# A change to a kernel

A Trainium2 kernel in raw Bass. Each change is traced through the code before it is run; then its result is given, and at the end why.

## The inputs

From the reference program:

~~~python
kernel_name = 'mk_rec_standalone_d1_rec_r8_a6d737'
_drawn_inputs = setup_inputs
def setup_inputs(seed: int=0):
    np.random.seed(seed)
    _w = jnp.asarray
    def _rec_inputs():
        import jax
        import jax.numpy as jnp
        _rk = jax.random.key(seed)
        r_x = -0.000112629 + 1.00026 * jax.random.normal(jax.random.fold_in(_rk, 1), (1024, 50, 300), jnp.float32)
        r_label_embedding = -1.64977e-06 + 0.999867 * jax.random.normal(jax.random.fold_in(_rk, 2), (1024, 200, 300), jnp.float32)
        return (r_x, r_label_embedding)
    r_x, r_label_embedding = _rec_inputs()
    def _L0_rec_setup():
        import jax, jax.numpy as jnp
        import numpy as np
        E, U, C, T, N, B, K = (300, 300, 4, 8, 50, 512, 200)
        P = E * (E - 1) // 2
        PAD = jnp.float32(-2 ** 32 + 1)
        def _attn_pool(x, mask, w_a, b_a, w_b):
            score = jnp.exp((x @ w_a + b_a) @ w_b)
            score = jnp.where(mask == 0, PAD, score)
            p = jax.nn.softmax(score, axis=1)
            return jnp.einsum('bne,bn->be', x, p[..., 0])
        key = jax.random.key(seed)
        ks = jax.random.split(key, 20)
        s = 0.02
        return {'x': jax.random.normal(ks[0], (B, N, E), jnp.float32), 'label_embedding': jax.random.normal(ks[1], (B, K, U), jnp.float32), 'w1': jax.random.normal(ks[2], (E, T), jnp.float32) * s, 'b1': jnp.zeros((T,), jnp.float32), 'w2': jax.random.normal(ks[3], (T, 1), jnp.float32) * s, 'w3': jax.random.normal(ks[4], (E, T), jnp.float32) * s, 'b3': jnp.zeros((T,), jnp.float32), 'w4': jax.random.normal(ks[5], (T, 1), jnp.float32) * s, 'w5': jax.random.normal(ks[6], (2 * E, E), jnp.float32) * s, 'b5': jnp.zeros((E,), jnp.float32), 'w6': jax.random.normal(ks[7], (E, E), jnp.float32) * s, 'b6': jnp.zeros((E,), jnp.float32), 'w7': jax.random.normal(ks[8], (P, E), jnp.float32) * s, 'b7': jnp.zeros((E,), jnp.float32), 'w8': jax.random.normal(ks[9], (2 * E, U), jnp.float32) * s, 'b8': jnp.zeros((U,), jnp.float32), 'v': jax.random.uniform(ks[10], (E, C), jnp.float32)}
    _L0_rec_all = _L0_rec_setup()
    _L0_rec_in = {k: v for k, v in _L0_rec_all.items() if k in ('w1', 'b1', 'w2', 'w3', 'b3', 'w4', 'w5', 'b5', 'w6', 'b6', 'w7', 'b7', 'w8', 'b8', 'v')}
    del _L0_rec_all
    return {'r_x': r_x, 'r_label_embedding': r_label_embedding, 'L0_rec_w1': _L0_rec_in['w1'], 'L0_rec_b1': _L0_rec_in['b1'], 'L0_rec_w2': _L0_rec_in['w2'], 'L0_rec_w3': _L0_rec_in['w3'], 'L0_rec_b3': _L0_rec_in['b3'], 'L0_rec_w4': _L0_rec_in['w4'], 'L0_rec_w5': _L0_rec_in['w5'], 'L0_rec_b5': _L0_rec_in['b5'], 'L0_rec_w6': _L0_rec_in['w6'], 'L0_rec_b6': _L0_rec_in['b6'], 'L0_rec_w7': _L0_rec_in['w7'], 'L0_rec_b7': _L0_rec_in['b7'], 'L0_rec_w8': _L0_rec_in['w8'], 'L0_rec_b8': _L0_rec_in['b8'], 'L0_rec_v': _L0_rec_in['v']}
def setup_inputs(seed=0):
    import zlib
    import numpy as np
    out = dict(_drawn_inputs(seed))
    spreads = {'L0_rec_b1': (0.0, 0.8),
     'L0_rec_b3': (0.0, 0.8),
     'L0_rec_b5': (0.0, 0.1),
     'L0_rec_b6': (0.0, 0.1),
     'L0_rec_b7': (0.0, 0.1),
     'L0_rec_b8': (0.0, 0.1)}
    factors = {'L0_rec_w1': 8.0, 'L0_rec_w2': 8.0, 'L0_rec_w3': 8.0, 'L0_rec_w4': 8.0}
    for name, (base, spread) in spreads.items():
        noise = np.random.default_rng([zlib.crc32(name.encode()), seed]).standard_normal(out[name].shape)
        drawn = base * np.exp(spread * noise) if base else spread * noise
        out[name] = jnp.asarray(drawn.astype(out[name].dtype))
    for name, factor in factors.items():
        out[name] = (out[name] * factor).astype(out[name].dtype)
    return out
~~~

## The kernel

This version passes the check below. Parts that the changes do not touch are left out, as marked.

~~~python
from contextlib import ExitStack
import concourse.bass as bass
import numpy as np
from concourse import mybir
F32 = mybir.dt.float32
U32 = mybir.dt.uint32
BF16 = mybir.dt.bfloat16
ALU = mybir.AluOpType
ACT = mybir.ActivationFunctionType
AX = mybir.AxisListType
P = 128
# ... lines 12 to 31 stand in the diff
    for n in CUSTOM:
        units.append(("own", buf, 0, n))
        buf += 2
# ... lines 35 to 53 stand in the diff
    for i in range(7):
        q = p % REST
        tiles.append((2 * P + q, 2 * P + (q + 3 * i + 1 + p // REST) % REST))
    left, right = np.full(P, -1), np.full(P, -1)
# ... lines 58 to 61 left out
    left[28:50], right[28:50] = 2 * P + np.arange(22), 2 * P + np.arange(22) + 22
    tiles.append((left, right))
    return np.array([t[0] for t in tiles]), np.array([t[1] for t in tiles])
# ... lines 65 to 70 stand in the diff
    B, N, _ = x.shape
    K = label.shape[1]
    HID = w24.shape[0]
    VC = vleft.shape[1] // NT
    CHUNKS = [(c * P, min(P, E - c * P)) for c in range((E + P - 1) // P)]
    NCH = len(CHUNKS)
    NBT = B // P
    GB = 2
    G = NBT // GB
# ... lines 80 to 103 stand in the diff
    NWB = (NU + WUNITS - 1) // WUNITS
# ... lines 105 to 126 stand in the diff
        wts = sb("wts", [P, TT, 2, UB])
        out8 = sb("out8", [P, 2 * GB, E])
        score = sb("score", [P, GB, K])
        w5sb = sb("w5sb", [P, 2 * NCH, E])
        w6sb = sb("w6sb", [P, NCH, E])
        w8sb = sb("w8sb", [P, 2 * NCH, E])
        ubc = sb("ubc", [P, 2, E + 1])
        onehot = sb("onehot", [P, UB])
        both = sb("both", [P, 2, UB])
# ... lines 136 to 141 left out
        bcol = sb("bcol", [P, 3, NCH])
        gcol = sb("gcol", [P, NT])
        small = sb("small", [P, 3, 2, 3 * TT + 3 * PARTS])
        junk = sb("junk", [P, 2, 2, E], BF16)
        absjunk = sb("absjunk", [P, 2, E], BF16)
        absum = sb("absum", [P, 3, TT])
# ... lines 148 to 163 stand in the diff
        v_in = sem("v_in")
        w_in = sem("w_in")
        consts = sem("consts")
        vconsts = sem("vconsts")
        set_mm = sem("set_mm")
        u_ready = sem("u_ready")
        g_ready = sem("g_ready")
# ... lines 171 to 176 stand in the diff
        exp_done = sem("exp_done")
        link = sem("link")
        max_done = sem("max_done")
        prob_raw = sem("prob_raw")
        den_done = sem("den_done")
        wts_done = sem("wts_done")
        x_used = sem("x_used")
        pool_out = sem("pool_out")
# ... lines 185 to 190 stand in the diff
        w7_ready = sem("w7_ready")
        f7_out = sem("f7_out")
        out8_ready = sem("out8_ready")
        l_used = sem("l_used")
        out_stored = [sem(f"out_stored{k}") for k in range(2)]
        dots = [small[:, k, :, 0:TT] for k in range(3)]
        expo = [small[:, k, :, TT:2 * TT] for k in range(3)]
        prob = [small[:, k, :, 2 * TT:3 * TT] for k in range(3)]
        maxi = [small[:, k, :, 3 * TT:3 * TT + PARTS] for k in range(3)]
# ... lines 200 to 250 stand in the diff
        def _(sp):
            def rows_in(dst, src, s):
# ... lines 253 to 292 stand in the diff
                        sp.dma_start(tiles[r0:r1, j0:j0 + ni, :], src).then_inc(s, 16)
                else:
# ... lines 295 to 311 stand in the diff
            rows_in(w8sb[:, 0:NCH], w8[0:E, :], w_in)
            rows_in(w8sb[:, NCH:2 * NCH], w8[E:2 * E, :], w_in)
            sp.dma_start(brow[:], b8.rearrange("(o e) -> o e", o=1)).then_inc(w_in, 16)
            sp.dma_start(bcol[:].rearrange("p k c -> p (k c)"), bcols).then_inc(w_in, 16)
            for ph in range(-1, G + 1):
# ... lines 317 to 328 stand in the diff
                                s_load(n)
                    l0 = max(0, ph - 1) * GB * LC
                    for n in range(l0 + labels_by(ph, u - 1) // LR, l0 + labels_by(ph, u) // LR):
                        if n + LSLOTS < NBT * LC:
# ... lines 333 to 341 stand in the diff
        def _(pool):
            ki = [0]
            def step(ins):
                ki[0] += 1
                ins.then_inc(consts, 1)
                pool.wait_ge(consts, ki[0])
            step(nc.gpsimd.memset(ident[:], 0.0))
# ... lines 349 to 375 stand in the diff
        @block.tensor
        def _(pe):
            ops = [0]
            def side_bank():
                ops[0] += 1
                if ops[0] > 2:
                    pe.wait_ge(side_ev, ops[0] - 2)
                return side[(ops[0] - 1) % 2]
            def turn(src):
                dst = side_bank()
                for c, (o, n) in enumerate(CHUNKS):
                    mm = pe.transpose(dst[0:n, c * P:(c + 1) * P], src[:, o:o + n], ident[:])
                mm.then_inc(side_mm, 1)
            def pool_rows(s):
                if s >= 2:
                    pe.wait_ge(pool_out, s - 1)
                pe.wait_ge(wts_done, 2 * (s + 1))
                dst = pooled[s % 2]
                for t in range(T):
                    for j in range(PARTS):
                        c = next(c for c in range(XCH) if CHUNK[c][0] == j and CHUNK[c][1] <= t < CHUNK[c][2])
                        pe.matmul(dst[j * M:(j + 1) * M, 0:E], wts[:, j * T + t].rearrange("p h b -> p (h b)"),
                                  xring[:, (s * XCH + c) % XSLOTS, t - CHUNK[c][1], :], start=(t == 0), stop=(t == T - 1))
                for j in range(PARTS):
# ... lines 400 to 421 stand in the diff
                _, _, j0, n = UNITS[u]
                k = g * NU + u
                if u == 0 and g >= 2:
                    pe.wait_ge(f7_out, (g - 1) * GB)
                pe.wait_ge(c_ready, k + 1)
                pe.wait_ge(w7_ready, k + 1)
                first = UNIT_TILE[u - u % WUNITS]
                for j in range(n):
                    t = UNIT_TILE[u] + j
                    rows = P if t < NT - 1 else LAST_ROWS
                    w = wring[0:rows, (g * NWB + u // WUNITS) % WSLOTS, (t - first) * E:(t - first + 1) * E]
                    for b in range(GB):
                        lhs = cring[0:rows, k % CSLOTS, (j0 + j) * L + b * P:(j0 + j) * L + (b + 1) * P]
                        mm = pe.matmul(acc[(g * GB + b) % 4][:, 0:E], lhs, w, start=(t == 0), stop=(t == NT - 1))
                mm.then_inc(c_used, 1)
            def last_layer(m):
                dst, b = side_bank(), m % GB
                pe.matmul(dst[:, 0:E], ones[:], brow[:], start=True, stop=False)
                for c, (_, n) in enumerate(CHUNKS):
                    pe.matmul(dst[:, 0:E], f6T[0:n, c, b * P:(b + 1) * P], w8sb[0:n, c, :], start=False, stop=False)
                for c, (_, n) in enumerate(CHUNKS):
                    mm = pe.matmul(dst[:, 0:E], f7T[0:n, b, c, :], w8sb[0:n, NCH + c, :],
# ... lines 444 to 467 stand in the diff
                            turn(flat7[:, b, :])
                    if ph >= 1 and u == OUT8:
                        pe.wait_ge(side_ev, ops[0])
# ... lines 471 to 475 left out
        def _(act):
            ops = [0]
            def side_bank():
                ops[0] += 1
                act.wait_ge(side_mm, ops[0])
                return side[(ops[0] - 1) % 2]
            def cp(dst, src):
                return nc.scalar.activation(dst, src, ACT.Copy)
            def biased(dst, src, col):
                return nc.scalar.activation(dst, src, ACT.Identity, bias=col)
            def absolute(s, q):
                c, t, _ = ROWS[2 * q]
# ... lines 488 to 494 stand in the diff
                                     accum_out=absum[:, s % 3, at:at + 1]).then_inc(abs_done, 1)
            def exps(s):
                act.wait_ge(dots_done, TT * (s + 1))
                for hd in range(2):
                    ins = nc.scalar.activation(expo[s % 3][:, hd, :], dots[s % 3][:, hd, :], ACT.Exp,
                                               bias=ubc[:, hd, E:E + 1])
                ins.then_inc(exp_done, 1)
            def softexp(s):
                k = s % 3
                act.wait_ge(max_done, s + 1)
                nc.scalar.activation(prob[k], expo[k], ACT.Exp).then_inc(prob_raw, 1)
            def pools_out(s):
                act.wait_ge(den_done, 2 * (s + 1))
# ... lines 508 to 524 stand in the diff
                    biased(f6T[0:n, c, :], src[0:n, 0:L], bcol[0:n, 1, c:c + 1]).then_inc(side_ev, 1)
            def f7_turned(b):
                src = side_bank()
                for c, (_, n) in enumerate(CHUNKS):
                    ins = biased(f7T[0:n, b, c, :], src[0:n, c * P:(c + 1) * P], bcol[0:n, 2, c:c + 1])
                ins.then_inc(side_ev, 1)
            def w7_load(n):
                g, k = n // NWB, n % NWB
                a, z = UNIT_TILE[k * WUNITS] * E, UNIT_TILE[min((k + 1) * WUNITS, NU)] * E
                if n >= WSLOTS:
                    before = n - WSLOTS
                    act.wait_ge(c_used, before // NWB * NU + min((before % NWB + 1) * WUNITS, NU))
                act.dma_start(wring[:, n % WSLOTS, 0:z - a], w7p[:, a:z]).then_inc(w7_in[n % WSLOTS], 16)
            def w7_scale(k):
# ... lines 539 to 543 left out
                for t in range(UNIT_TILE[u], UNIT_TILE[u + 1]):
                    w = wring[:, n % WSLOTS, (t - first) * E:(t - first + 1) * E]
                    ins = nc.scalar.activation(w, w, ACT.Copy, scale=gcol[:, t:t + 1])
                ins.then_inc(w7_ready, 1)
# ... lines 548 to 550 left out
            for ph in range(-1, G + 1):
# ... lines 552 to 555 left out
                    for k in range(AHEAD):
                        w7_scale(k)
# ... lines 558 to 580 stand in the diff
                            m = (ph - 1) * GB + b
                            cp(flat7[:, b, :], acc[m % 4][:, 0:E]).then_inc(f7_out, 1)
# ... lines 583 to 585 left out
                    if ph >= 1 and u == OUT8_OUT:
                        for b in range(GB):
                            m = (ph - 1) * GB + b
                            src = side_bank()
                            if m >= 2 * GB:
                                act.wait_ge(l_used, (m - 2 * GB + 1) * LC)
                            cp(out8[:, m % (2 * GB), :], src[:, 0:E]).then_inc(side_ev, 1)
                            act.wait_ge(side_ev, ops[0])
                            act.sem_inc(out8_ready, 1)
                    if 0 <= ph < G and u == F6_OUT:
# ... lines 596 to 602 stand in the diff
            nc.vector.tensor_copy(w2bc[:], w2sb[:].unsqueeze(2).to_broadcast([HID, 2, P])).then_inc(vconsts, 1)
            for hd in range(2):
# ... lines 605 to 611 left out
            dve.wait_ge(consts, 2)
            nc.vector.tensor_reduce(onehot[:], ident[:].rearrange("p (u f) -> p u f", f=FOLD), AX.X,
# ... lines 614 to 628 stand in the diff
                ins = nc.vector.scalar_tensor_tensor(
                    out=junk[:, k % 2, r % 2, :], in0=xring[:, n % XSLOTS, t - CHUNK[c][1], :], scalar=1.0,
                    in1=ubc[:, hd, 0:E], op0=ALU.mult, op1=ALU.mult, accum_out=dots[s % 3][:, hd, at:at + 1])
                if r % 2 == 1:
                    ins.then_inc(dots_done, 1)
            LINKS = 3 + 2 * len(ROUNDS)
            def linked(ins, n, j):
                ins.then_inc(link, 1)
# ... lines 637 to 639 left out
            def maxima(n):
                k = n % 3
                dve.wait_ge(exp_done, n + 1)
                dve.wait_ge(abs_done, (n + 1) * TT)
                linked(nc.vector.tensor_scalar(masked[:, k, :], absum[:, k, :], 0.0, None, ALU.is_equal), n, 1)
                carry()
                for hd in range(2):
                    ins = nc.vector.copy_predicated(expo[k][:, hd, :], masked[:, k, :].bitcast(U32),
                                                    padv[:].to_broadcast([P, TT]))
                linked(ins, n, 2)
                linked(nc.vector.tensor_reduce(maxi[k], by_part(expo[k]), AX.X, ALU.max), n, 3)
                carry()
                for i, d in enumerate(ROUNDS):
                    linked(nc.vector.stream_shuffle(maxo[k], maxi[k], [q ^ d for q in range(32)]), n, 4 + 2 * i)
                    linked(nc.vector.tensor_tensor(maxi[k], maxi[k], maxo[k], ALU.max), n, 5 + 2 * i)
                nc.vector.tensor_tensor(by_part(expo[k]), by_part(expo[k]),
                                        maxi[k].unsqueeze(3).to_broadcast([P, 2, PARTS, T]),
                                        ALU.subtract).then_inc(max_done, 1)
            def weights(n):
                k = n % 3
                dve.wait_ge(prob_raw, n + 1)
                if n >= 1:
                    dve.wait_ge(x_used, n)
                nc.vector.tensor_tensor(
                    wts[:], prob[k].rearrange("p h t -> p t h").unsqueeze(3).to_broadcast([P, TT, 2, UB]),
                    onehot[:].unsqueeze(1).unsqueeze(1).to_broadcast([P, TT, 2, UB]), ALU.mult).then_inc(wts_done, 1)
                nc.vector.tensor_reduce(part[k], by_part(prob[k]), AX.X, ALU.add).then_inc(wts_done, 1)
            def denominators(n):
                dve.wait_ge(x_used, n + 1)
                nc.vector.scalar_tensor_tensor(
                    out=denjunk[:], in0=pooled[n % 2][:, E:E + 2], scalar=1.0, in1=headmask[:], op0=ALU.mult,
                    op1=ALU.mult, accum_out=den[:, n % 2, 0:1]).then_inc(den_done, 1)
                dve.wait_ge(den_done, 2 * n + 1)
                nc.vector.reciprocal(den[:, n % 2, 1:2], den[:, n % 2, 0:1]).then_inc(den_done, 1)
            def products(g, u):
                left, buf, j0, n = UNITS[u]
# ... lines 676 to 682 stand in the diff
                if k >= CSLOTS:
                    dve.wait_ge(c_used, k - CSLOTS + 1)
                cut = lambda a: a[0:rows, j0 * L:(j0 + n) * L].rearrange("p (j l) -> p j l", l=L)
# ... lines 686 to 696 stand in the diff
            def label_row(m, q):
                n, r = m * LC + q // LR, q % LR
                if q == 0:
                    dve.wait_ge(out8_ready, m + 1)
                    if m >= GB:
                        dve.wait_ge(out_stored[m % GB], 16 * (m // GB))
                if r == 0:
                    dve.wait_ge(l_in[n % LSLOTS], 16 * (n // LSLOTS + 1))
                row_in = lring[:, n % LSLOTS, r, :]
                ins = nc.vector.scalar_tensor_tensor(
                    out=row_in, in0=row_in, scalar=1.0, in1=out8[:, m % (2 * GB), :], op0=ALU.mult, op1=ALU.mult,
                    accum_out=score[:, m % GB, q:q + 1])
                if r == LR - 1:
                    ins.then_inc(l_used, 1)
            for ph in range(-1, G + 1):
                for u in range(last_step(ph)):
# ... lines 713 to 727 stand in the diff
    given = {name: np.asarray(a) for name, a in inputs.items()}
    par = lambda name: given["L0_rec_" + name]
    left, right = tile_rows()
# ... lines 731 to 734 left out
    def by_row(a, index):
        taken = a[np.where(full, index, 0)]
        taken[~full] = 0
        return np.ascontiguousarray(taken.transpose(1, 0, 2).reshape(P, -1))
    def cols(b):
# ... lines 740 to 747 stand in the diff
        "w5": par("w5"),
        "w6": par("w6"),
# ... lines 750 to 758 left out
    args = [nc.dram_tensor(name, a.shape, mybir.dt.from_np(a.dtype), kind="ExternalInput").ap()
            for name, a in arrays.items()]
    users, labels = given["r_label_embedding"].shape[:2]
    args.append(nc.dram_tensor("scores", (users, labels), F32, kind="ExternalOutput").ap())
# ... lines 763 to 765 left out
~~~

## The check

Each version is built for the chip and then run in the instruction-level simulator with its race detector on. The run must end, and the outputs must be finite and agree with the reference within bounds. A version can fail by a data race, a semaphore race, a deadlock, NaN or inf, wrong values, a read of memory that it has not written, or a refusal by the build. The simulator fills memory that was never written with NaN and refuses most reads of bytes that still belong to an earlier tile. The race detector takes semaphore waits and drains, with what follows from them, as order. Queue order serves between TensorE's matmuls and transposes, except in the row-tile case below; on another engine it does not order a compute instruction's write after an earlier compute instruction's read, whatever the distance. It also counts as data races, when nothing orders them, two engines on one PSUM bank and 32-partition quadrant, reads included; two matmuls from different row tiles of one tiling mode into one bank and quadrant; and two Pool instructions in which different Q7 cores both read or both write the same 16 partitions, the cores being counted from each operand's start partition. A wait on an engine's compute instruction covers its earlier compute instructions. Most reads of SBUF or PSUM bytes last written under another tensor's name are refused, padding included.

## Change 1, to the kernel above

~~~diff
--- before.py
+++ after.py
@@ -12,20 +12,32 @@
 E = 300
 PAD = float(-2 ** 32 + 1)
 REST = E - 2 * P
+FOLD = 4
 QUAD = 4
 CUSTOM = (4, 4, 1)
+NA, NB, ND = 8, 8, 3
+LEFTS = ("A32", "A64", "B32", "B64", "B96", "C")
 def unit_table():
     units, buf = [], 0
-    for k in range(16):
+    for k in range(NA):
         first = 1 if k == 0 else 0
         units.append(("A", buf, first, QUAD - first))
         units.append(("B", buf, 0, QUAD))
+        if k == 0:
+            units.append(("A32", buf, 0, 1))
+        units.append(("A64", buf, first, QUAD - first))
+        for left in ("B32", "B64", "B96", "C"):
+            units.append((left, buf, 0, QUAD))
         buf += 1
-    for k in range(16):
-        units.append(("B", buf, 0, QUAD if k < 15 else QUAD - 1))
-        units.append(("A", buf, 0, QUAD))
+    for k in range(NB):
+        first = 1 if k == 0 else 0
+        units.append(("B", buf, first, QUAD - first))
+        if k == 0:
+            units.append(("B32", buf, 0, 1))
+        units.append(("B64", buf, first, QUAD - first))
+        units.append(("C", buf, 0, QUAD))
         buf += 1
-    for k in range(11):
+    for k in range(ND):
         units.append(("A", buf, 0, QUAD))
         units.append(("B", buf, 0, QUAD))
         buf += 1
@@ -35,19 +47,21 @@
     return units, buf
 def tile_rows():
     p = np.arange(P)
-    base = {"A": p, "B": P + p}
+    base = {"A": p, "B": P + p, "C": 2 * P + p % 32}
+    for name in LEFTS[:-1]:
+        base[name] = "AB".index(name[0]) * P + (p + int(name[1:])) % P
     units, _ = unit_table()
     tiles = []
     for left, buf, j0, n in units:
         for j in range(j0, j0 + n):
             if left == "own":
                 break
-            if buf < 16:
+            if buf < NA:
                 right = (p + QUAD * buf + j) % P
-            elif buf < 32:
-                right = P + (p + QUAD * (buf - 16) + j + 1) % P
+            elif buf < NA + NB:
+                right = P + (p + QUAD * (buf - NA) + j) % P
             else:
-                right = 2 * P + (p + QUAD * (buf - 32) + j) % REST
+                right = 2 * P + 32 + (p + QUAD * (buf - NA - NB) + j) % 12
             tiles.append((base[left], right))
     half = np.concatenate([np.arange(64), P + np.arange(64)])
     tiles.append((half, half + 64))
@@ -65,6 +79,8 @@
 LAST_ROWS = 50
 UNITS, BUFS = unit_table()
 NU = len(UNITS)
+OWN = NA + NB + ND
+LAST_USE = [max(k for k, u in enumerate(UNITS) if u[1] == b or u[0] == "own" and u[1] == b - 1) for b in range(BUFS)]
 NT = sum(u[3] for u in UNITS)
 UNIT_TILE = [sum(u[3] for u in UNITS[:k]) for k in range(NU + 1)]
 def rec_kernel(nc, x, label, w13, w24, w5, w6, w8, bcols, b8, w7p, vleft, vright, out):
@@ -80,24 +96,24 @@
     L = GB * P
     NS = 2 * NBT
     GS = 2 * GB
-    FOLD = 4
     UB = P // FOLD
     M = 2 * UB
     PARTS = P // 2 // UB
-    TM, LEFT = N // FOLD, N % FOLD
-    T = TM + 1
+    T = N // FOLD
     TT = PARTS * T
     CUTS = [(0, T)] if T <= 7 else [(0, 7), (7, T)]
     CHUNK = [(j, t0, t1) for j in range(PARTS) for t0, t1 in CUTS]
     XT = max(t1 - t0 for _, t0, t1 in CHUNK)
     XCH = len(CHUNK)
     XROWS = 2 * TT
-    XSLOTS = 6
+    XSLOTS = 9
+    HALVES = [GS] + [NS - GS] + [0] * (G - 1)
+    FIRST = [sum(HALVES[:k]) for k in range(len(HALVES))]
     ROUNDS = [1 << k for k in range(FOLD.bit_length() - 1)]
     LR = 5
     LC = K // LR
-    LSLOTS = 5
-    SSLOTS = 3
+    LSLOTS = 13
+    SSLOTS = 2
     CSLOTS = 4
     WSLOTS = 3
     WUNITS = 2
@@ -105,22 +121,24 @@
     AHEAD = 2
     WCOLS = WUNITS * QUAD * E
     HEAD_ROWS = 8
-    X_UNTIL = 68
-    LABEL_FROM = 8
+    X_UNTIL = 75
+    LABEL_FROM = 11
     ctx = ExitStack()
     with ctx:
         def sb(name, shape, dt=F32):
             return ctx.enter_context(nc.sbuf_tensor(name, shape, dt))
         def sem(name):
             return ctx.enter_context(nc.semaphore(name))
-        xring = sb("xring", [P, XSLOTS, XT, E])
-        lring = sb("lring", [P, LSLOTS, LR, E])
+        stream = sb("stream", [P, max(XSLOTS * XT, LSLOTS * LR) * E])
+        xring = stream[:, 0:XSLOTS * XT * E].rearrange("p (k t e) -> p k t e", k=XSLOTS, t=XT)
+        lring = stream[:, 0:LSLOTS * LR * E].rearrange("p (k r e) -> p k r e", k=LSLOTS, r=LR)
         wring = sb("wring", [P, WSLOTS, WCOLS])
         sring = sb("sring", [P, SSLOTS, QUAD * L])
         cring = sb("cring", [P, CSLOTS, QUAD * L])
-        hT = sb("hT", [P, 2, NCH, L])
+        hT = sb("hT", [P, G, NCH, L])
+        lefts = sb("lefts", [P, len(LEFTS), L])
         f6T = sb("f6T", [P, NCH, L])
-        poolT = sb("poolT", [P, NCH, 2, L])
+        poolT = sb("poolT", [P, 2, NCH, 2, P // 2])
         flat = sb("flat", [P, 2, E])
         flat7 = sb("flat7", [P, GB, E])
         f7T = sb("f7T", [P, GB, NCH, P])
@@ -148,16 +166,19 @@
         masked = sb("masked", [P, 3, TT])
         padv = sb("padv", [P, 1])
         tick = sb("tick", [P, 1])
-        w1T = sb("w1T", [HID, 2, E + 1])
+        w1T = cring[0:HID, 0, 0:2 * E + 2].rearrange("p (k e) -> p k e", k=2)
         w2sb = sb("w2sb", [HID, 2])
         w2bc = sb("w2bc", [HID, 2, P])
         scratch = wring[:].rearrange("p s c -> p (s c)")
         vl, vr, vp = (scratch[:, k * NT * VC:(k + 1) * NT * VC] for k in range(3))
-        A_ROWS, B_ROWS = P + 64, P + 65
-        C_ROWS = P + REST - 1
-        hrows = [nc.dram_tensor(f"hrows{k}", [A_ROWS + B_ROWS + C_ROWS, L], F32, kind="Internal").ap()
-                 for k in range(2)]
+        A_ROWS, B_ROWS = P + 64, P + 96
+        C_ROWS, D_ROWS = P + REST - 1, P + 11
+        hrows = [nc.dram_tensor(f"hrows{k}", [A_ROWS + B_ROWS + C_ROWS + D_ROWS, L], F32, kind="Internal").ap()
+                 for k in range(G)]
         A0, B0, C0 = 0, A_ROWS, A_ROWS + B_ROWS
+        D0 = C0 + C_ROWS
+        STORES = 2 + -(-C_ROWS // REST) + -(-D_ROWS // 12)
+        LEFT_LOADS = 9
         bank = [ctx.enter_context(nc.psum_tensor(f"bank{k}", [P, 512], F32)) for k in range(8)]
         acc, pooled, side = bank[0:4], bank[4:6], bank[6:8]
         setup_in = sem("setup_in")
@@ -171,6 +192,7 @@
         x_in = [sem(f"x_in{k}") for k in range(XSLOTS)]
         l_in = [sem(f"l_in{k}") for k in range(LSLOTS)]
         s_in = [sem(f"s_in{k}") for k in range(SSLOTS)]
+        left_in = sem("left_in")
         w7_in = [sem(f"w7_in{k}") for k in range(WSLOTS)]
         dots_done = sem("dots_done")
         abs_done = sem("abs_done")
@@ -185,6 +207,7 @@
         side_mm = sem("side_mm")
         side_ev = sem("side_ev")
         h_ready = sem("h_ready")
+        a_stored = sem("a_stored")
         h_stored = sem("h_stored")
         c_ready = sem("c_ready")
         c_used = sem("c_used")
@@ -200,51 +223,41 @@
         maxo = [small[:, k, :, 3 * TT + PARTS:3 * TT + 2 * PARTS] for k in range(3)]
         part = [small[:, k, :, 3 * TT + 2 * PARTS:3 * TT + 3 * PARTS] for k in range(3)]
         by_part = lambda a: a.rearrange("p h (j t) -> p h j t", t=T)
-        x_v = x.rearrange("(s b) n e -> s b n e", b=UB)
+        x_v = x.rearrange("(s b) (f t) e -> s (b f) t e", b=UB, f=FOLD)
         label_v = label.rearrange("(m p) (c r) e -> m p c r e", p=P, r=LR)
         out_v = out.rearrange("(m p) k -> m p k", p=P)
         TAIL_STEPS = GB * LC
         ROWS = [(c, t, hd) for c, (_, t0, t1) in enumerate(CHUNK) for t in range(t0, t1) for hd in range(2)]
-        def x_landed(n):
-            loads = lambda m: 1 + LEFT if CHUNK[m % XCH][2] == T else 1
-            return 16 * sum(loads(m) for m in range(n % XSLOTS, n + 1, XSLOTS))
         def x_rows_by(ph, u):
             if ph == -1:
-                return min((u + 1) * HEAD_ROWS, GS * XROWS)
-            if ph >= G - 1:
+                return min((u + 1) * HEAD_ROWS, HALVES[0] * XROWS)
+            if ph == G:
                 return 0
-            return GS * XROWS * min(u + 1, X_UNTIL) // X_UNTIL
-        x_row_counts = [x_rows_by(0, u) - (x_rows_by(0, u - 1) if u else 0) for u in range(NU)]
-        def label_level(with_x):
-            rows = [x_row_counts[u] if with_x else 0 for u in range(NU)]
-            level = 0.0
-            while sum(max(0.0, level - rows[u]) for u in range(LABEL_FROM, NU)) < GB * K:
-                level += 0.01
-            share = [max(0.0, level - rows[u]) if u >= LABEL_FROM else 0.0 for u in range(NU)]
-            return [min(GB * K, int(sum(share[:u + 1]) + 0.5)) for u in range(NU - 1)] + [GB * K]
-        label_done = {True: label_level(True), False: label_level(False)}
+            return HALVES[ph + 1] * XROWS * min(u + 1, X_UNTIL) // X_UNTIL
         def labels_by(ph, u):
             if ph < 1 or u < 0:
                 return 0
-            return min((u + 1) * LR, GB * K) if ph == G else label_done[ph < G - 1][u]
+            if ph == G:
+                return min((u + 1) * LR, GB * K)
+            return GB * K * max(0, u + 1 - LABEL_FROM) // (NU - LABEL_FROM)
         def x_end(ph, s):
             u = 0
             while x_rows_by(ph, u) < (s + 1) * XROWS:
                 u += 1
             return u
         def after_half(ph, u, head, late):
-            if ph >= G - 1:
+            if ph == G:
                 return []
             back = head if ph == -1 else late
-            return [s for s in range(GS) if x_end(ph, s) + back == u]
+            return [FIRST[ph + 1] + s for s in range(HALVES[ph + 1]) if x_end(ph, s) + back == u]
         def last_step(ph):
-            return {-1: x_end(-1, GS - 1) + 7, G: TAIL_STEPS}.get(ph, NU)
+            return {-1: x_end(-1, GS - 1) + 8, G: TAIL_STEPS}.get(ph, NU)
         EXP, SOFT, MAX, WEIGH = (0, 0), (1, 1), (1, 1), (2, 2)
-        POOL, DEN, POOL_OUT = (2, 3), (3, 4), (3, 4)
-        TURN, TURN_OUT = (4, 5), (4, 6)
-        MIX, MIX_OUT = (5, 7), (5, 8)
+        POOL, DEN, POOL_OUT = (2, 3), (6, 8), (6, 8)
+        TURN, TURN_OUT = (6, 9), (6, 11)
+        MIX, MIX_OUT = (6, 12), (6, 14)
         X_LOAD = (3, 4)
-        F7_OUT, F7_TURN, F7_TURNED, OUT8, OUT8_OUT = 1, 1, 2, 3, 4
+        F7_OUT, F7_TURN, F7_TURNED, OUT8, OUT8_OUT = 1, 2, 3, 4, 5
         F6, F6_OUT = 10, 11
         block = ctx.enter_context(nc.Block())
         @block.sync
@@ -253,40 +266,45 @@
                 full = E // P
                 sp.dma_start(dst[:, 0:full, :], src[0:full * P, :].rearrange("(c p) n -> p c n", p=P)).then_inc(s, 16)
                 sp.dma_start(dst[0:E - full * P, full, :], src[full * P:E, :]).then_inc(s, 16)
-            def x_load(n, main=True, left=True):
+            def x_load(n):
                 j, t0, t1 = CHUNK[n % XCH]
-                src, slot, s = x_v[n // XCH * PARTS + j], xring[:, n % XSLOTS], x_in[n % XSLOTS]
-                if main:
-                    rows = src[:, 0:FOLD * TM, :].rearrange("b (f t) e -> b f (t e)", f=FOLD)
-                    z = min(t1, TM)
-                    sp.dma_start(slot[:, 0:z - t0, :].rearrange("p t e -> p (t e)"),
-                                 rows[:, :, t0 * E:z * E]).then_inc(s, 16)
-                if left and t1 == T:
-                    for f in range(LEFT):
-                        sp.dma_start(slot[f:P:FOLD, TM - t0, :], src[:, FOLD * TM + f, :]).then_inc(s, 16)
+                sp.dma_start(xring[:, n % XSLOTS, 0:t1 - t0, :],
+                             x_v[n // XCH * PARTS + j, :, t0:t1, :]).then_inc(x_in[n % XSLOTS], 16)
             def l_load(n):
                 sp.dma_start(lring[:, n % LSLOTS], label_v[n // LC, :, n % LC]).then_inc(l_in[n % LSLOTS], 16)
             def turned(g, row, pitch, rows, tiles):
-                return bass.AP(hrows[g % 2].tensor, row * L, [[L, rows], [pitch * L, tiles], [1, L]])
+                return bass.AP(hrows[g].tensor, row * L, [[L, rows], [pitch * L, tiles], [1, L]])
+            def left_load(g):
+                sp.wait_ge(h_stored, 16 * STORES * (g + 1))
+                for k, name in enumerate(LEFTS):
+                    dst, s = lefts[:, k, :], left_in
+                    if name == "C":
+                        for q in range(4):
+                            sp.dma_start(dst[32 * q:32 * q + 32], hrows[g][C0:C0 + 32]).then_inc(s, 16)
+                    else:
+                        row = (A0 if name[0] == "A" else B0) + int(name[1:])
+                        sp.dma_start(dst, hrows[g][row:row + P]).then_inc(s, 16)
             def s_load(n):
                 g, buf = n // BUFS, n % BUFS
                 slot, s = sring[:, n % SSLOTS], s_in[n % SSLOTS]
                 if buf == 0:
-                    sp.wait_ge(h_stored, 16 * 8 * (g + 1))
-                if buf < 43:
-                    row = (A0 + QUAD * buf if buf < 16 else B0 + QUAD * (buf - 16) + 1 if buf < 32
-                           else C0 + QUAD * (buf - 32))
-                    src = bass.AP(hrows[g % 2].tensor, row * L, [[L, P], [1, QUAD * L]])
+                    sp.wait_ge(a_stored, 16 * 2 * (g + 1))
+                if buf < OWN:
+                    row = (A0 + QUAD * buf if buf < NA else B0 + QUAD * (buf - NA) if buf < NA + NB
+                           else D0 + QUAD * (buf - NA - NB))
+                    src = bass.AP(hrows[g].tensor, row * L, [[L, P], [1, QUAD * L]])
                     sp.dma_start(slot, src).then_inc(s, 16)
+                    if buf == 0:
+                        left_load(g)
                     return
                 tiles = slot.rearrange("p (j l) -> p j l", l=L)
-                own, left = (buf - 43) // 2, (buf - 43) % 2
+                own, left = (buf - OWN) // 2, (buf - OWN) % 2
                 if own < 2:
                     j0 = 1 - own
                     if own == 0:
                         half = 0 if left else 64
-                        sp.dma_start(tiles[0:64, 0, :], hrows[g % 2][A0 + half:A0 + half + 64]).then_inc(s, 16)
-                        sp.dma_start(tiles[64:P, 0, :], hrows[g % 2][B0 + half:B0 + half + 64]).then_inc(s, 16)
+                        sp.dma_start(tiles[0:64, 0, :], hrows[g][A0 + half:A0 + half + 64]).then_inc(s, 16)
+                        sp.dma_start(tiles[64:P, 0, :], hrows[g][B0 + half:B0 + half + 64]).then_inc(s, 16)
                     i0, ni = (0, 3) if own == 0 else (3, 4)
                     for k, (r0, r1) in enumerate(((0, REST), (REST, 2 * REST), (2 * REST, P))):
                         src = turned(g, C0, 0, r1 - r0, ni) if left else turned(g, C0 + 3 * i0 + 1 + k, 3, r1 - r0, ni)
@@ -295,17 +313,14 @@
                     for r in range(4):
                         pitch = 0 if left else 3 * L
                         row = C0 + 40 + r + (0 if left else 3)
-                        src = bass.AP(hrows[g % 2].tensor, row * L, [[pitch, 7], [1, L]])
+                        src = bass.AP(hrows[g].tensor, row * L, [[pitch, 7], [1, L]])
                         sp.dma_start(tiles[7 * r:7 * r + 7, 0, :], src).then_inc(s, 16)
                     row = C0 + (0 if left else 22)
-                    sp.dma_start(tiles[28:LAST_ROWS, 0, :], hrows[g % 2][row:row + 22]).then_inc(s, 16)
-            sp.dma_start(w1T[:], w13.rearrange("h (k e) -> h k e", k=2)).then_inc(setup_in, 16)
+                    sp.dma_start(tiles[28:LAST_ROWS, 0, :], hrows[g][row:row + 22]).then_inc(s, 16)
+            sp.dma_start(w1T, w13.rearrange("h (k e) -> h k e", k=2)).then_inc(setup_in, 16)
             sp.dma_start(w2sb[:], w24).then_inc(setup_in, 16)
             for n in range(XSLOTS):
-                x_load(n, left=False)
-            sp.wait_ge(vconsts, 1)
-            for n in range(XSLOTS):
-                x_load(n, main=False)
+                x_load(n)
             rows_in(w5sb[:, 0:NCH], w5[0:E, :], w_in)
             rows_in(w5sb[:, NCH:2 * NCH], w5[E:2 * E, :], w_in)
             rows_in(w6sb, w6, w_in)
@@ -317,12 +332,13 @@
                 if ph == 0:
                     for n in range(SSLOTS):
                         s_load(n)
+                if ph == 1:
+                    sp.wait_ge(x_used, NS)
                     for n in range(LSLOTS):
                         l_load(n)
                 for u in range(last_step(ph)):
                     if 0 <= ph < G:
-                        done = [b for b in range(BUFS) if u == (2 * b + 1 if b < 43 else 86 + (b - 43) // 2)]
-                        for b in done:
+                        for b in [b for b in range(BUFS) if LAST_USE[b] == u]:
                             n = ph * BUFS + b + SSLOTS
                             if n < G * BUFS:
                                 sp.wait_ge(c_ready, ph * NU + u + 1)
@@ -333,9 +349,9 @@
                             sp.wait_ge(l_used, n + 1)
                             l_load(n + LSLOTS)
                     for s in after_half(ph, u, *X_LOAD):
-                        sp.wait_ge(x_used, (ph + 1) * GS + s + 1)
+                        sp.wait_ge(x_used, s + 1)
                         for c in range(XCH):
-                            n = ((ph + 1) * GS + s) * XCH + c
+                            n = s * XCH + c
                             if n + XSLOTS < NS * XCH:
                                 x_load(n + XSLOTS)
         @block.gpsimd
@@ -349,27 +365,22 @@
             step(nc.gpsimd.affine_select(out=ident[:], in_=ident[:], compare_op=ALU.not_equal, fill=1.0,
                                          base=0, pattern=[[-1, P]], channel_multiplier=1))
             def rows_out(g):
-                pool.wait_ge(h_ready, 3 * (g + 1))
-                h, dst = hT[:, g % 2], hrows[g % 2]
-                pool.dma_start(dst[A0:A0 + P], h[:, 0, :]).then_inc(h_stored, 16)
-                pool.dma_start(dst[A0 + P:A0 + A_ROWS], h[0:A_ROWS - P, 0, :]).then_inc(h_stored, 16)
+                pool.wait_ge(h_ready, GS * (g + 1))
+                h, dst = hT[:, g], hrows[g]
                 pool.dma_start(dst[B0:B0 + P], h[:, 1, :]).then_inc(h_stored, 16)
                 pool.dma_start(dst[B0 + P:B0 + B_ROWS], h[0:B_ROWS - P, 1, :]).then_inc(h_stored, 16)
                 for r in range(0, C_ROWS, REST):
                     n = min(REST, C_ROWS - r)
                     pool.dma_start(dst[C0 + r:C0 + r + n], h[0:n, 2, :]).then_inc(h_stored, 16)
+                for r in range(0, D_ROWS, 12):
+                    n = min(12, D_ROWS - r)
+                    pool.dma_start(dst[D0 + r:D0 + r + n], h[32:32 + n, 2, :]).then_inc(h_stored, 16)
             def scores_out(m):
                 pool.wait_ge(l_used, (m + 1) * LC)
                 pool.dma_start(out_v[m], score[:, m % GB, :]).then_inc(out_stored[m % GB], 16)
-            rows_out(0)
-            for g in range(1, G):
-                if g >= 2:
-                    scores_out((g - 2) * GB)
+            for g in range(G):
                 rows_out(g)
-                if g >= 2:
-                    for b in range(1, GB):
-                        scores_out((g - 2) * GB + b)
-            for m in range((G - 2) * GB, NBT):
+            for m in range(NBT):
                 scores_out(m)
             for b in range(GB):
                 pool.wait_ge(out_stored[b], 16 * G)
@@ -400,22 +411,23 @@
                     mm = pe.matmul(dst[j * M:(j + 1) * M, E:E + 2], both[:].rearrange("p h b -> p (h b)"),
                                    part[s % 3][:, :, j], start=True, stop=True)
                 mm.then_inc(x_used, 1)
-            def mix(g):
+            def mix(s):
                 pe.wait_ge(w_in, 16 * 12)
-                pe.wait_ge(side_ev, ops[0])
-                for o, n in CHUNKS:
-                    dst = side_bank()
+                dst = side_bank()
+                pe.wait_ge(side_ev, ops[0] - 1)
+                for c, (o, n) in enumerate(CHUNKS):
                     for q in range(2 * NCH):
                         nk = CHUNKS[q % NCH][1]
-                        mm = pe.matmul(dst[0:n, 0:L], w5sb[0:nk, q, o:o + n], poolT[0:nk, q % NCH, q // NCH, :],
+                        mm = pe.matmul(dst[0:n, c * P // 2:(c + 1) * P // 2], w5sb[0:nk, q, o:o + n],
+                                       poolT[0:nk, s % 2, q % NCH, q // NCH, :],
                                        start=(q == 0), stop=(q == 2 * NCH - 1))
-                    mm.then_inc(side_mm, 1)
+                mm.then_inc(side_mm, 1)
             def linear(g):
-                pe.wait_ge(h_ready, 3 * (g + 1))
+                pe.wait_ge(h_ready, GS * (g + 1))
                 for o, n in CHUNKS:
                     dst = side_bank()
                     for c, (_, nk) in enumerate(CHUNKS):
-                        mm = pe.matmul(dst[0:n, 0:L], w6sb[0:nk, c, o:o + n], hT[0:nk, g % 2, c, :],
+                        mm = pe.matmul(dst[0:n, 0:L], w6sb[0:nk, c, o:o + n], hT[0:nk, g, c, :],
                                        start=(c == 0), stop=(c == NCH - 1))
                     mm.then_inc(side_mm, 1)
             def unit(g, u):
@@ -444,24 +456,24 @@
                                    start=False, stop=(c == NCH - 1))
                 mm.then_inc(side_mm, 1)
             pe.wait_ge(setup_in, 32)
-            pe.wait_ge(vconsts, 4)
+            pe.wait_ge(vconsts, 3)
             for hd in range(2):
                 pe.matmul(side[hd][:, 0:E + 1], w2bc[:, hd, :], w1T[:, hd, :],
                           start=True, stop=True).then_inc(set_mm, 1)
             pe.wait_ge(consts, 2)
             pe.wait_ge(u_ready, 2)
-            pe.wait_ge(vconsts, 7)
+            pe.wait_ge(vconsts, 6)
             for ph in range(-1, G + 1):
                 for u in range(last_step(ph)):
                     if 0 <= ph < G:
                         unit(ph, u)
                     for s in after_half(ph, u, *POOL):
-                        pool_rows((ph + 1) * GS + s)
+                        pool_rows(s)
                     for s in after_half(ph, u, *TURN):
-                        pe.wait_ge(pool_out, (ph + 1) * GS + s + 1)
+                        pe.wait_ge(pool_out, s + 1)
                         turn(flat[:, s % 2, :])
-                    if GS - 1 in after_half(ph, u, *MIX):
-                        mix(ph + 1)
+                    for s in after_half(ph, u, *MIX):
+                        mix(s)
                     if ph >= 1 and u == F7_TURN:
                         for b in range(GB):
                             pe.wait_ge(f7_out, (ph - 1) * GB + b + 1)
@@ -488,7 +500,7 @@
                 n, k = s * XCH + c, s * TT + q
                 at = CHUNK[c][0] * T + t
                 if t == CHUNK[c][1]:
-                    act.wait_ge(x_in[n % XSLOTS], x_landed(n))
+                    act.wait_ge(x_in[n % XSLOTS], 16 * (n // XSLOTS + 1))
                 if k >= 2:
                     act.wait_ge(abs_done, k - 1)
                 nc.scalar.activation(absjunk[:, k % 2, :], xring[:, n % XSLOTS, t - CHUNK[c][1], :], ACT.Abs,
@@ -508,17 +520,22 @@
                 nc.scalar.activation(flat[:, s % 2, :], pooled[s % 2][:, 0:E], ACT.Copy,
                                      scale=den[:, s % 2, 1:2]).then_inc(pool_out, 1)
             def pools_turned(s):
-                src, b = side_bank(), s % GS * (P // 2)
+                src = side_bank()
                 for c, (_, n) in enumerate(CHUNKS):
-                    ins = cp(poolT[0:n, c, :, b:b + P // 2].rearrange("p h (j u) -> p h j u", u=UB),
+                    ins = cp(poolT[0:n, s % 2, c].rearrange("p h (j u) -> p h j u", u=UB),
                              src[0:n, c * P:(c + 1) * P].rearrange("p (j h u) -> p h j u", h=2, u=UB))
                 ins.then_inc(side_ev, 1)
-            def features_out(g):
+            def features_out(s):
+                src, g, b = side_bank(), s // GS, s % GS * (P // 2)
                 for c, (_, n) in enumerate(CHUNKS):
-                    src = side_bank()
-                    biased(hT[0:n, g % 2, c, :], src[0:n, 0:L], bcol[0:n, 0, c:c + 1]).then_inc(side_ev, 1)
-                    act.wait_ge(side_ev, ops[0])
-                    act.sem_inc(h_ready, 1)
+                    ins = biased(hT[0:n, g, c, b:b + P // 2], src[0:n, c * P // 2:(c + 1) * P // 2],
+                                 bcol[0:n, 0, c:c + 1])
+                ins.then_inc(side_ev, 1)
+                act.wait_ge(side_ev, ops[0])
+                act.sem_inc(h_ready, 1)
+                if s % GS == GS - 1:
+                    act.dma_start(hrows[g][A0:A0 + P], hT[:, g, 0, :]).then_inc(a_stored, 16)
+                    act.dma_start(hrows[g][A0 + P:A0 + A_ROWS], hT[0:A_ROWS - P, g, 0, :]).then_inc(a_stored, 16)
             def linear_out():
                 for c, (_, n) in enumerate(CHUNKS):
                     src = side_bank()
@@ -558,23 +575,23 @@
                 for u in range(last_step(ph)):
                     rows0 = x_rows_by(ph, u - 1) if u else 0
                     for q in range((rows0 + 1) // 2, (x_rows_by(ph, u) + 1) // 2):
-                        absolute((ph + 1) * GS + q // TT, q % TT)
+                        absolute(FIRST[ph + 1] + q // TT, q % TT)
                     for s in after_half(ph, u, *EXP):
-                        exps((ph + 1) * GS + s)
+                        exps(s)
                     for s in after_half(ph, u, *SOFT):
-                        softexp((ph + 1) * GS + s)
+                        softexp(s)
                     if 0 <= ph < G:
                         if u % WUNITS == 0 and ph * NWB + u // WUNITS + 2 < G * NWB:
                             w7_load(ph * NWB + u // WUNITS + 2)
                         if ph * NU + u + AHEAD < G * NU:
                             w7_scale(ph * NU + u + AHEAD)
                     for s in after_half(ph, u, *POOL_OUT):
-                        pools_out((ph + 1) * GS + s)
+                        pools_out(s)
                     for s in after_half(ph, u, *TURN_OUT):
-                        pools_turned((ph + 1) * GS + s)
-                    if GS - 1 in after_half(ph, u, *MIX_OUT):
+                        pools_turned(s)
+                    for s in after_half(ph, u, *MIX_OUT):
                         act.wait_ge(w_in, 16 * 12)
-                        features_out(ph + 1)
+                        features_out(s)
                     if ph >= 1 and u == F7_OUT:
                         act.wait_ge(c_used, ph * NU)
                         for b in range(GB):
@@ -596,7 +613,6 @@
                         linear_out()
         @block.vector
         def _(dve):
-            nc.vector.memset(xring[:, len(CUTS) - 1::len(CUTS), TM - CUTS[-1][0], :], 0.0).then_inc(vconsts, 1)
             nc.vector.memset(ones[:], 1.0).then_inc(vconsts, 1)
             nc.vector.memset(padv[:], PAD).then_inc(vconsts, 1)
             dve.wait_ge(setup_in, 32)
@@ -614,15 +630,15 @@
                                     ALU.add).then_inc(vconsts, 1)
             nc.vector.tensor_reduce(headmask[:], ident[:].rearrange("p (j h u) -> p h j u", h=2, u=UB), AX.XY,
                                     ALU.add).then_inc(vconsts, 1)
+            dve.wait_ge(vconsts, 5)
+            nc.vector.tensor_copy(both[:], onehot[:].unsqueeze(1).to_broadcast([P, 2, UB])).then_inc(vconsts, 1)
             dve.wait_ge(vconsts, 6)
-            nc.vector.tensor_copy(both[:], onehot[:].unsqueeze(1).to_broadcast([P, 2, UB])).then_inc(vconsts, 1)
-            dve.wait_ge(vconsts, 7)
             def score_row(s, r):
                 c, t, hd = ROWS[r]
                 at = CHUNK[c][0] * T + t
                 n = s * XCH + c
                 if t == CHUNK[c][1] and hd == 0:
-                    dve.wait_ge(x_in[n % XSLOTS], x_landed(n))
+                    dve.wait_ge(x_in[n % XSLOTS], 16 * (n // XSLOTS + 1))
                 k = s * TT + r // 2
                 if r % 2 == 0 and k >= 2:
                     dve.wait_ge(dots_done, k - 1)
@@ -676,7 +692,7 @@
                 k, nb = g * NU + u, g * BUFS + buf
                 rows = P if u < NU - 1 else LAST_ROWS
                 if u == 0:
-                    dve.wait_ge(h_ready, 3 * (g + 1))
+                    dve.wait_ge(h_ready, GS * (g + 1))
                 dve.wait_ge(s_in[nb % SSLOTS], 16 * landed(g, buf))
                 if left == "own":
                     dve.wait_ge(s_in[(nb + 1) % SSLOTS], 16 * landed(g, buf + 1))
@@ -686,11 +702,14 @@
                 if left == "own":
                     in0 = cut(sring[:, (nb + 1) % SSLOTS])
                 else:
-                    in0 = hT[0:rows, g % 2, "AB".index(left), :].unsqueeze(1).to_broadcast([rows, n, L])
+                    one = hT[:, g, "AB".index(left), :] if left in ("A", "B") else lefts[:, LEFTS.index(left), :]
+                    in0 = one.unsqueeze(1).to_broadcast([P, n, L])
+                if u == 2:
+                    dve.wait_ge(left_in, 16 * LEFT_LOADS * (g + 1))
                 nc.vector.tensor_tensor(cut(cring[:, k % CSLOTS]), in0, cut(sring[:, nb % SSLOTS]),
                                         ALU.mult).then_inc(c_ready, 1)
             def loads_of(buf):
-                return 1 if buf < 43 else (5, 5, 3, 3, 5, 5)[buf - 43]
+                return 1 if buf < OWN else (5, 5, 3, 3, 5, 5)[buf - OWN]
             def landed(g, buf):
                 n = g * BUFS + buf
                 return sum(loads_of(k % BUFS) for k in range(n % SSLOTS, n + 1, SSLOTS))
@@ -713,15 +732,15 @@
                     if 0 <= ph < G:
                         products(ph, u)
                     for r in range(x_rows_by(ph, u - 1) if u else 0, x_rows_by(ph, u)):
-                        score_row((ph + 1) * GS + r // XROWS, r % XROWS)
+                        score_row(FIRST[ph + 1] + r // XROWS, r % XROWS)
                     for q in range(labels_by(ph, u - 1), labels_by(ph, u)):
                         label_row((ph - 1) * GB + q // K, q % K)
                     for s in after_half(ph, u, *MAX):
-                        maxima((ph + 1) * GS + s)
+                        maxima(s)
                     for s in after_half(ph, u, *WEIGH):
-                        weights((ph + 1) * GS + s)
+                        weights(s)
                     for s in after_half(ph, u, *DEN):
-                        denominators((ph + 1) * GS + s)
+                        denominators(s)
 def kernel(**inputs):
     import concourse.bacc as bacc
     from concourse.bass_utils import run_bass_kernel_spmd
@@ -740,8 +759,12 @@
         padded = np.zeros((3 * P,), b.dtype)
         padded[:E] = b
         return padded.reshape(3, P).T
+    x = given["r_x"]
+    rows = -(-x.shape[1] // FOLD) * FOLD
+    padded_x = np.zeros((x.shape[0], rows, x.shape[2]), x.dtype)
+    padded_x[:, :x.shape[1]] = x
     arrays = {
-        "x": given["r_x"],
+        "x": padded_x,
         "label": given["r_label_embedding"],
         "w13": np.concatenate([par("w1").T, par("b1")[:, None], par("w3").T, par("b3")[:, None]], 1),
         "w24": np.concatenate([par("w2"), par("w4")], 1),
~~~

### Trace

1. Hunks in order.
- Unit table: new left names, `NA, NB, ND = 8, 8, 3`, lefts rotated by 32/64/96.
- `tile_rows`: matching pair rows.
- `OWN`, `LAST_USE`.
- Constants: XSLOTS 9, LSLOTS 13, SSLOTS 2, `HALVES`.
- SBUF: `stream` shared by `xring` and `lring`, `lefts`, `hT` per group, `poolT` per half, `w1T` inside `cring`.
- DRAM `hrows` per group plus a D area.
- Semaphores `left_in` and `a_stored`; schedule functions and offsets.
- SP: single x load, `left_load`, `LAST_USE` reloads, labels after `x_used` NS.
- Pool: stores B, C, D; all `rows_out` come first.
- PE: `mix` per half. ACT: `features_out` per half and the A stores. DVE: no x memset, lefts in `products`. Host: x padded to 52 rows.

2. Pair coverage. NT: the A buffers give 31+32+1+31+4·32=223, B gives 31+1+31+32=95, D gives 24, own gives 9, so 351 as before. A-A offsets 1..31, 32, 33..63 and `half` for 64 cover all. B-A with lefts B, B32, B64, B96 covers 128 offsets. C (`p % 32`) over d 0..31 meets every right, and D covers the last 12. NU is 57+25+6+3=91. Are the DRAM rows enough? The A maximum is 28+127+3=158 of 192; B96 ends at 223 of 224; D's maximum is 8+127+3=138 of 139. Closed.

3. Space. stream is 78000 B against 80400; sring −4096, hT +6144, lefts +6144, poolT −3072, w1T −2408, net +312 B. The visible tensors sum to 203600 B through `absum`, and the remaining listed or inferable ones add about 5 KB (gcol 1404, w2bc 1024, brow 1200, ident, ones, masked), against about 208 KiB. The passing version stands 312 B below this. Lines 136-141 are left out, so the exact sum cannot be formed; a small risk only.

4. Setup. `w1T` takes 602 of slot 0's 1024 elements in `cring`, written by DMA under that name and read by PE before `products` can write, since DVE waits for `h_ready` first. `vconsts`: ones, padv, w2bc make 3, matching `pe.wait_ge(vconsts, 3)`; onehot, headmask make 5; both makes 6. Closed.

5. x path. T=13, and chunks of 7 and 6 rows make 4 per half. `(b f)` merges, because b's stride is four times f's. Padding rows are zeros from the host, so `absum` is 0 and the mask applies as before. One load per slot use gives `16 * (n // XSLOTS + 1)`. Half s reloads n+9 after `x_used` s+1. Closed.

6. Aliasing of `lring` on `xring`. SP waits `sp.wait_ge(x_used, NS)` before any label load. PE's `x_used` follows `wts_done`, which follows DVE's scores and, through `abs_done`, ACT's reads. Same tensor name. 13·5·300 elements fit exactly. Closed.

7. Side bank order. In phase 0 the half ends fall at u=6,12,18,24,31,37,43,49,56,62,68,74. PE turns at +9 and mixes at +12; ACT empties at +11 and +14. The order is linear at 10, turn 15, mix 18, turn 21, ...; ACT's is 11, 17, 20, 23, ... and the last is 88 < 91. They agree. `mix` waits `ops[0] - 1`, the turn's evacuation. Its three groups share a bank but run one after another; a later start clears bits, not data, as the Trainium skill's PSUM page says. `poolT[s % 2]` is rewritten only after ACT took mix(s-2). Closed.

8. s ring. BUFS=25. Buffers 19 and 20 load after units up to 87, 21 and 22 after 88, 23 and 24 after 89, and the next group's buffers 0 and 1 after 90. `left_load` issues 5+4=9 loads and `LEFT_LOADS = 9`. For the next group it runs after `c_ready` covers unit 90, so `lefts` is free, and `left_in` has only one group's loads outstanding. Closed.

9. The store semaphores. Are the counts right? Per group `a_stored` gets 2·16; `h_stored` gets 2 + 4 + 12 = 18 DMAs, and STORES = 2+4+12 = 18. The totals match. Can other increments meet the waits? For g=0, SP's waits are 32 and 288. `HALVES` is `[4, 12, 0, 0]`, so groups 1, 2 and 3 all finish in phase 0: ACT issues the A stores at steps 38, 63 and 88. Nothing on ACT waits for `a_stored` between them.

10. SP first asks for group 1 at phase 0, u=90: `if buf == 0: sp.wait_ge(a_stored, 16 * 2 * (g + 1))` = 64. By then the stores of groups 2 and 3 have been issued or may be, adding up to 64 more. With group 0 at 32, can two stores of group 2 raise the count to 64 while group 1's have not landed? Does the shared ACT queue order them? The Trainium skill's DMA page says completion is not FIFO per issuing engine, and that two DMAs in flight on one semaphore can satisfy a wait meant for the first.

11. The same for `h_stored`. Pool runs `for g in range(G): rows_out(g)`, each held only by `h_ready`. The wait in `left_load(1)` is 16·18·2 = 576, while groups 2 and 3 can bring the count to 1152. No wait for group 1's stores precedes group 2's issue. Before the change, group g+1's features were made in phase g, so SP's wait for one group preceded, in its own x loads, the data for the following group. That ordering is gone: all x loads are issued before u=90 of phase 0, where SP waits for group 1.

12. Remaining places. `labels_by` gives 5 per step from u=11 and 400 at u=90. F7 steps 1, 2, 3 and OUT8 4, 5 keep PE and ACT in order. `scores_out` follows all `rows_out`, which finish from phase 0's data, so no cycle appears. `hT[:, g]` is never rewritten. `den` and `flat` are guarded by `pool_out` and by ACT's own earlier wait on the turn.

13. Weighing. Space and values look sound, and no deadlock is found. The fault is the shared counting on `h_stored`: a wait for group 1 that groups 2 and 3 can meet. Unordered reads of `hrows` follow from it, but the semaphore condition is met at the wait itself. It depends on the code's order, not on a rare timing, though in time the earlier stores have probably landed and values would come out right. Forecast: a semaphore race.

Verdict before the run: it fails with a semaphore race (chance of passing: 24 in 100).

### Result

The version failed with a semaphore race.

~~~text
SemaphoreRace: SP (I-229) waits for semaphore $150 h_stored >= 576, which can be met by Pool (I-1124) (incremented it to 304), Pool (I-1125) (incremented it to 320), Pool (I-1126) (incremented it to 336), Pool (I-1127) (incremented it to 352), Pool (I-1128) (incremented it to 368), Pool (I-1129) (incremented it to 384), Pool (I-1130) (incremented it to 400), Pool (I-1131) (incremented it to 416), Pool (I-1132) (incremented it to 432), Pool (I-1133) (incremented it to 448), Pool (I-1134) (incremented it to 464), Pool (I-1135) (incremented it to 480), Pool (I-1136) (incremented it to 496), Pool (I-1137) (incremented it to 512), Pool (I-1138) (incremented it to 528), Pool (I-1139) (incremented it to 544), Pool (I-1140) (incremented it to 560), Pool (I-1141) (incremented it to 576) and also by Pool (I-1143) (incremented it to 592), Pool (I-1144) (incremented it to 608), Pool (I-1145) (increm
~~~

## Trying a fix

Steps 9 to 11 already found this fault. The message is step 11's: SP (I-229) waits `h_stored` >= 576, group 1's 16·18·2; Pool (I-1124) to (I-1141) run from 304 to 576, and later Pool increments start at 592, where the text is soon cut. `a_stored` is also one semaphore for all groups. Each group needs its own counts.

~~~diff
--- before.py
+++ after.py
@@ -208,6 +208,6 @@
         side_ev = sem("side_ev")
         h_ready = sem("h_ready")
-        a_stored = sem("a_stored")
-        h_stored = sem("h_stored")
+        a_stored = [sem(f"a_stored{k}") for k in range(G)]
+        h_stored = [sem(f"h_stored{k}") for k in range(G)]
         c_ready = sem("c_ready")
         c_used = sem("c_used")
@@ -276,5 +276,5 @@
                 return bass.AP(hrows[g].tensor, row * L, [[L, rows], [pitch * L, tiles], [1, L]])
             def left_load(g):
-                sp.wait_ge(h_stored, 16 * STORES * (g + 1))
+                sp.wait_ge(h_stored[g], 16 * STORES)
                 for k, name in enumerate(LEFTS):
                     dst, s = lefts[:, k, :], left_in
@@ -289,5 +289,5 @@
                 slot, s = sring[:, n % SSLOTS], s_in[n % SSLOTS]
                 if buf == 0:
-                    sp.wait_ge(a_stored, 16 * 2 * (g + 1))
+                    sp.wait_ge(a_stored[g], 16 * 2)
                 if buf < OWN:
                     row = (A0 + QUAD * buf if buf < NA else B0 + QUAD * (buf - NA) if buf < NA + NB
@@ -368,12 +368,12 @@
                 pool.wait_ge(h_ready, GS * (g + 1))
                 h, dst = hT[:, g], hrows[g]
-                pool.dma_start(dst[B0:B0 + P], h[:, 1, :]).then_inc(h_stored, 16)
-                pool.dma_start(dst[B0 + P:B0 + B_ROWS], h[0:B_ROWS - P, 1, :]).then_inc(h_stored, 16)
+                pool.dma_start(dst[B0:B0 + P], h[:, 1, :]).then_inc(h_stored[g], 16)
+                pool.dma_start(dst[B0 + P:B0 + B_ROWS], h[0:B_ROWS - P, 1, :]).then_inc(h_stored[g], 16)
                 for r in range(0, C_ROWS, REST):
                     n = min(REST, C_ROWS - r)
-                    pool.dma_start(dst[C0 + r:C0 + r + n], h[0:n, 2, :]).then_inc(h_stored, 16)
+                    pool.dma_start(dst[C0 + r:C0 + r + n], h[0:n, 2, :]).then_inc(h_stored[g], 16)
                 for r in range(0, D_ROWS, 12):
                     n = min(12, D_ROWS - r)
-                    pool.dma_start(dst[D0 + r:D0 + r + n], h[32:32 + n, 2, :]).then_inc(h_stored, 16)
+                    pool.dma_start(dst[D0 + r:D0 + r + n], h[32:32 + n, 2, :]).then_inc(h_stored[g], 16)
             def scores_out(m):
                 pool.wait_ge(l_used, (m + 1) * LC)
@@ -535,6 +535,6 @@
                 act.sem_inc(h_ready, 1)
                 if s % GS == GS - 1:
-                    act.dma_start(hrows[g][A0:A0 + P], hT[:, g, 0, :]).then_inc(a_stored, 16)
-                    act.dma_start(hrows[g][A0 + P:A0 + A_ROWS], hT[0:A_ROWS - P, g, 0, :]).then_inc(a_stored, 16)
+                    act.dma_start(hrows[g][A0:A0 + P], hT[:, g, 0, :]).then_inc(a_stored[g], 16)
+                    act.dma_start(hrows[g][A0 + P:A0 + A_ROWS], hT[0:A_ROWS - P, g, 0, :]).then_inc(a_stored[g], 16)
             def linear_out():
                 for c, (_, n) in enumerate(CHUNKS):
~~~

Each group's semaphores now receive exactly what SP waits for: 2 stores to 32 and 18 stores to 288, so no store of another group can meet the wait. With G = 4 the patch adds six semaphores and no SBUF. `left_in` stays safe, because the next group's loads follow `c_ready` of unit 90, after DVE's wait. A second fault hidden behind this one, in left-out lines or in PSUM and slot order, is the remaining risk; passing is likelier than not. Chance of passing: 77 in 100.

The patched version passed the check.

The run confirms that counting each group's stores on its own semaphores cures the fault, and no second fault appeared; the patched version was not run on a chip. No order is added and nothing of the change is given up: the halves, aliasing and store order stay, at the price of six more semaphores. The `a_stored` hunks were not tested alone. `left_in` needs no mend, as the forecast argued.

## Why change 1 failed

The rule comes from the message and the Trainium skill's DMA page: DMAs in flight on one semaphore can pass a wait early. Before the change, `scores_out((g - 2) * GB)` stood ahead of `rows_out(g)`, and its `l_used` wait held group 2's stores until phase 1, after SP's wait for group 1. A chip has the hazard too, but no run here shows whether a wrong value would follow.

The trace in hindsight. The forecast of the failing run was right, by the right cause; step 11 decided it. Step 3 is false: "The visible tensors sum to 203600 B through `absum`"; they sum to 203636 without `gcol` and 205040 with it. Step 9 is false: "`HALVES` is `[4, 12, 0, 0]`"; it is `[4, 12, 0, 0, 0]`. Step 2's "The A maximum is 28+127+3=158 of 192" is false: `left_load` reads A64 up to row 64+127=191, which still fits. Step 3's total rests on left-out lines, and step 13's "probably landed" is a guess. The pass of the patched version settles, for the check, the doubts on space, side banks and `lring`. `a_stored` is not named by the message, and no run tested it alone.

To carry over. When a change lets several groups be produced before the consumer waits for an early one, check every cumulative DMA semaphore they share. On such a DMA semaphore, an increment that a wait does not count must be ordered after the wait or after the increments that the wait counts. Where neither holds, a semaphore for each group keeps the other groups' stores out of the count.
